# A change to a kernel

A Trainium2 kernel in raw Bass. Each change is traced through the code before it is run; then its result is given, and at the end why.

## The inputs

The reference program's inputs, by name, type and shape:

~~~text
L0_attn_x: float32 [2, 1024, 512]
L0_attn_Wq: float32 [512, 512]
L0_attn_bq: float32 [512]
L0_attn_Wk: float32 [512, 512]
L0_attn_bk: float32 [512]
L0_attn_Wv: float32 [512, 512]
L0_attn_bv: float32 [512]
L0_attn_Wo: float32 [512, 512]
L0_attn_bo: float32 [512]
L0_ffn_gate_w: float32 [1792, 512]
L0_ffn_gate_su: float32 [1792, 4]
L0_ffn_gate_sv: float32 [4, 512]
L0_ffn_up_w: float32 [1792, 512]
L0_ffn_up_su: float32 [1792, 4]
L0_ffn_up_sv: float32 [4, 512]
L0_ffn_down_w: float32 [512, 1792]
L0_ffn_down_su: float32 [512, 4]
L0_ffn_down_sv: float32 [4, 1792]
L1_attn_in_proj_w: float32 [10304, 512]
L1_attn_conv_weight: float32 [6144, 4]
L1_attn_conv_bias: float32 [6144]
L1_attn_dt_bias: float32 [64]
L1_attn_A_log: float32 [64]
L1_attn_D: float32 [64]
L1_attn_norm_weight: float32 [4096]
L1_attn_out_proj_w: float32 [512, 4096]
L1_ffn_w_gate_up: float32 [2752, 512]
L1_ffn_w_down: float32 [512, 1376]
~~~

## The kernel

This version passes the check below. Parts that the changes do not touch are left out, as marked.

~~~python
from contextlib import ExitStack
import concourse.bass as bass
from concourse import mybir
ALU = mybir.AluOpType
ACT = mybir.ActivationFunctionType
AX = mybir.AxisListType
F32 = mybir.dt.float32
F32R = mybir.dt.float32r
BF16 = mybir.dt.bfloat16
B, L, D = 2, 1024, 512
P = 128
TT = L // P
KT = D // P
HALF = 512
EPS = 1e-5
NEG = -1e30
AH, HD = 32, 16
QUAD = 4
NQ = AH // QUAD
# ... lines 20 to 26 left out
MH, MP, MN, MG, MK = 64, 64, 128, 8, 4
# ... lines 28 to 32 left out
CPH = HALF // P
# ... lines 34 to 41 left out
def build(nc, x, w_attn, qk_bias, bv, bo, w_ffn0, lr0, lr0_const, w_ffn1,
          w_mamba, w_dt, conv_par, dt_bias, a_log, d_skip, out):
    ctx = ExitStack()
    with ctx:
        def sb(name, shape, dt=F32, stack=ctx):
            return stack.enter_context(nc.sbuf_tensor(name, shape, dt))
        def sem(name):
            return ctx.enter_context(nc.semaphore(name))
        banks = ctx.enter_context(nc.psum_tensor("banks", [P, 8, HALF], F32))
        bank = [banks[:, i, :] for i in range(8)]
        X = sb("X", [P, TT, D])
# ... lines 53 to 58 left out
        after = sb("after", [P, P])
        after_r = sb("after_r", [P, P], F32R)
        quarter = sb("quarter", [P, P])
        half_neg = sb("half_neg", [P, TT])
        stats = sb("stats", [P, 2, TT, 6])
        mv = sb("mv", [P, 2, TT, 2])
        var_eps = sb("var_eps", [P, 2, TT])
        neg_mean = sb("neg_mean", [P, 2, TT])
        rstd = sb("rstd", [P, 2, TT])
        shift = sb("shift", [P, 2, TT])
        with ExitStack() as s:
            sb("under_xn", [P, XN_AT], stack=s)
            xn = sb("xn", [P, 2, D], stack=s)
        with ExitStack() as s:
            sb("under_x_next", [P, TT * AH * VW], stack=s)
            x_next = sb("x_next", [P, TT, D], stack=s)
        with ExitStack() as s:
            V = sb("V", [P, TT, AH, VW], stack=s)
            with ExitStack() as s2:
                stack_q = [sb("stack_q0", [P, QUAD, L], F32R, stack=s2)]
# ... lines 79 to 92 stand in the diff
                mt_hi = sb("mt_hi", [QUAD * TT, P], F32R, stack=s2)
                mt_lo = sb("mt_lo", [QUAD * TT, P], F32R, stack=s2)
                rsum = sb("rsum", [P, CPH, QUAD], stack=s2)
                with ExitStack() as s3:
                    wv_raw = sb("wv_raw", [P, KT, D], stack=s3)
                    wv_hi = sb("wv_hi", [P, KT, D], F32R, stack=s3)
                    wv_lo = sb("wv_lo", [P, KT, D], F32R, stack=s3)
                    bv_sb = sb("bv_sb", [P, D], stack=s3)
                with ExitStack() as s3:
                    stack_q.append(sb("stack_q1", [P, QUAD, L], F32R, stack=s3))
                    stack_k.append(sb("stack_k1", [P, QUAD, L], F32R, stack=s3))
        with ExitStack() as s:
            sb("under_values", [P, TT, AH, VW], stack=s)
            wo_raw = sb("wo_raw", [P, KT, D], stack=s)
            wo_hi = sb("wo_hi", [P, KT, D], F32R, stack=s)
            wo_lo = sb("wo_lo", [P, KT, D], F32R, stack=s)
            bo_sb = sb("bo_sb", [P, D], stack=s)
        with ExitStack() as s:
# ... lines 111 to 118 left out
            sg = sb("sg", [P, 2, HALF], stack=s)
            hf = sb("hf", [P, 2, HALF], stack=s)
            h_hi = [sb(f"h_hi{i}", [P, L], F32R, stack=s) for i in range(2)]
            h_lo = [sb(f"h_lo{i}", [P, L], F32R, stack=s) for i in range(2)]
        with ExitStack() as s:
# ... lines 124 to 126 left out
            with ExitStack() as s2:
# ... lines 128 to 137 left out
                xbc = [sb(f"xbc{i}", [P, CT, HALF], stack=s2) for i in range(2)]
                carry = sb("carry", [P, CT, MK - 1], stack=s2)
                conv = [sb(f"conv{i}", [P, HALF], stack=s2) for i in range(2)]
# ... lines 141 to 165 left out
                ss = sb("ss", [P, 1], stack=s2)
                rg = sb("rg", [P, 1], stack=s2)
                yn = sb("yn", [P, GI], stack=s2)
                yt_hi = sb("yt_hi", [P, XT, P], F32R, stack=s2)
                yt_lo = sb("yt_lo", [P, XT, P], F32R, stack=s2)
        consts_ready = sem("consts_ready")
        phase_end = sem("phase_end")
        held_waits = sem("held_waits")
        x_in = [sem("x_in0"), sem("x_in1")]
        x_kept = [sem("x_kept0"), sem("x_kept1")]
        out_done = [sem("out_done0"), sem("out_done1")]
        var_ready, rstd_ready = [sem("post_var"), sem("pre_var")], [sem("post_rstd"), sem("pre_rstd")]
        y_normed, x_added = sem("y_normed"), sem("x_added")
        xn_ready, xt_done, xt_hi, xt_free = (sem(n) for n in ("xn_ready", "xt_done", "xt_hi", "xt_free"))
        wv_in, wv_ready, v_used = sem("wv_in"), sem("wv_ready"), sem("v_used")
        wo_in, wo_ready, at_done, at_hi, at_free, o_done, o_free = (
            sem(n) for n in ("wo_in", "wo_ready", "at_done", "at_hi", "at_free", "o_done", "o_free"))
        wqk_in, wqk_ready, wqk_used = sem("wqk_in"), sem("wqk_ready"), sem("wqk_used")
        ring_done, ring_free = sem("ring_done"), sem("ring_free")
        part_hi_ready, part_lo_ready = sem("part_hi_ready"), sem("part_lo_ready")
        stacked = [[sem(f"stacked{par}_{h}") for h in range(QUAD)] for par in range(2)]
        ones_rows = sem("ones_rows")
        mx_ready, mask_built = sem("mx_ready"), sem("mask_built")
        mt_ready, mt_in = sem("mt_ready"), sem("mt_in")
        st_done = [sem("st_done0"), sem("st_done1")]
        exp_done = [sem("exp_done0"), sem("exp_done1")]
        masked = [sem("masked0"), sem("masked1")]
        pv_done, ot_ready, o_zero = sem("pv_done"), sem("ot_ready"), sem("o_zero")
        F = [{n: sem(f"{n}_{i}") for n in (
            "raw_in0", "raw_in1", "lr_const", "lr_zero", "lr_ready", "lr_done", "weff", "w_ready", "g_done", "u_done", "sg_done",
            "hf_done", "hi_done", "h_ready", "dn_done", "dn_used")}
            for i in range(2)]
        dt_turned_mm, dt_turned_ready = sem("dt_turned_mm"), sem("dt_turned_ready")
        dt_w_in, dt_w_ready, dt_mm, dt_sum, dt_soft, dt_a, dt_cs, dt_exp = (
            sem(n) for n in ("dt_w_in", "dt_w_ready", "dt_mm", "dt_sum", "dt_soft", "dt_a", "dt_cs", "dt_exp"))
        m_raw_in = [sem("m_raw_in0"), sem("m_raw_in1")]
        m_hi, m_split, cpar_in = sem("m_hi"), sem("m_split"), sem("cpar_in")
        gt_ready, m_zero = sem("gt_ready"), sem("m_zero")
        proj_done, gate_done = sem("proj_done"), sem("gate_done")
        pre_ready, conv_ready, cth_ready, xbc_ready = (
            sem(n) for n in ("pre_ready", "conv_ready", "cth_ready", "xbc_ready"))
        gate_th, gate_used = sem("gate_th"), sem("gate_used")
        xtr_done, x_tm_ready = sem("xtr_done"), sem("x_tm_ready")
        bc_done, bc_ready = sem("bc_done"), sem("bc_ready")
        au_ready, d_done, decay_ready, m_ready = (sem(n) for n in ("au_ready", "d_done", "decay_ready", "m_ready"))
        pool_x = sem("pool_x")
        inter_done, inter_used, intra_done, y_ready = (
            sem(n) for n in ("inter_done", "inter_used", "intra_done", "y_ready"))
        ss_ready, rg_ready, yn_ready = sem("ss_ready"), sem("rg_ready"), sem("yn_ready")
        yt_done, yt_hi_ready, yt_ready, mo_done, mo_used = (
            sem(n) for n in ("yt_done", "yt_hi_ready", "yt_ready", "mo_done", "mo_used"))
        st_mm, state_ready, state_dec = sem("st_mm"), sem("state_ready"), sem("state_dec")
# ... lines 218 to 221 left out
        def held(eng, semaphore, value):
            eng.wait_ge(semaphore, value)
            eng.sem_inc(held_waits, 1)
        def leave(eng, b, phase):
            eng.drain().then_inc(phase_end, 1)
        def enter(eng, b, phase):
            held(eng, phase_end, START + b * (5 * PHASES) + 5 * phase)
        STEPS = [(s, (j,)) for s in range(2) for j in range(CPH * (s + 1))]
        PIECES = [(h, i, s, min((i + 1) * P - s * HALF, HALF), s == i // CPH)
                  for h in range(QUAD) for i in range(TT) for s in range(i // CPH + 1)]
        NS, NP = len(STEPS), len(PIECES)
        def blocks(n):
            s, keys = STEPS[n]
            at, out = 0, []
            for j in keys:
                lo = max(j * P - s * HALF, 0)
                out.append((j, lo, at, HALF - lo))
                at += HALF - lo
            return out
# ... lines 241 to 249 stand in the diff
                for _ in range(count):
                    if pieces:
                        yield "piece", *pieces.pop(0)
            def project(f, use):
                yield "proj", f, use, 0
                yield "proj", f, use, 1
                yield "proj_hi", f, use
# ... lines 257 to 283 stand in the diff
                        yield "score", t, n, q
                        turning = n == NS - 2 and q < 2 and t + 1 < NQ
                        if n == NS - 2 and q == 1 and t + 1 < NQ:
                            yield "maxima", t + 1
                            yield "maxima_out", t + 1
                        yield from some(0 if turning else 2 if n in (2, 3) and q == 0 else 1)
                    if n > 0:
                        yield "values", t, n - 1
                    if n == 1 and t > 0:
                        yield "turn", t - 1, 1
                        yield "turn_out", t - 1, 1
# ... lines 295 to 302 stand in the diff
        ORDER = list(attention_order())
        RING_USES = [o for o in ORDER if o[0] in ("piece", "values_in", "maxima", "turn") or o[0] == "proj" and o[3] == 0]
        RING_ENDS = [o[:3] for o in ORDER if o[0] in ("piece", "values_in", "maxima", "turn") or o[0] == "proj" and o[3]]
        RING = len(RING_ENDS)
        FREED = {"piece": "piece", "values_in": "values_out", "turn": "turn_out"}
        FREES = [o for o in ORDER if o[0] in FREED.values()]
        FREE = len(FREES)
        def release(use):
            kind, *arg = use
            if kind == "proj":
                return "part_lo_ready", 4 * arg[0] + arg[1] + 1, ORDER.index(("proj_lo", *arg[:2]))
            if kind == "maxima":
                return "mt_ready", arg[0] + 1, ORDER.index(("maxima_out", *arg))
            end = (FREED[kind], *arg)
            return "ring_free", FREES.index(end) + 1, ORDER.index(end)
        def ring_banks():
            last, bank_of, before = {}, {}, {}
            for use in RING_USES:
                started_at = ORDER.index(use)
# ... lines 322 to 324 left out
                bank_of[use[:3]], before[use[:3]] = k, last.get(k)
                last[k] = release(use)
# ... lines 327 to 329 left out
        RING_BANK, BEFORE, FIRST_SCORES = ring_banks()
        FREE_COUNTS = {"part_lo_ready": (part_lo_ready, 16), "mt_ready": (mt_ready, NQ), "ring_free": (ring_free, FREE)}
# ... lines 332 to 343 left out
        def m_uses(last):
            uses = []
            for c in range(TT):
                s = c // CPH
                if not (last and s == 1):
                    uses += [("proj", s * CT + ft) for ft in PROJ_AT[c % CPH]]
                uses.append(("gate", c))
            return uses
        @block.sync
        def _(sp):
            sp.wait_ge(consts_ready, 1)
            def x_half(row, h):
                return x[row].rearrange("(t p) d -> p t d", p=P)[:, h * CPH:(h + 1) * CPH, :]
            for h in range(2):
                sp.dma_start(x_next[:, h * CPH:(h + 1) * CPH, :], x_half(0, h)).then_inc(x_in[h], 16)
            with sp.Fori(0, B) as b:
                enter(sp, b, ATT)
                def load_qk(f):
                    if f > 0:
                        held(sp, wqk_ready, b * 8 + 2 * f)
                    if f > 1:
                        held(sp, part_lo_ready, b * 16 + 4 * (f - 1))
                    sp.dma_start(wqk_raw[:], w_attn[KT + 2 * f:KT + 2 * f + 2].rearrange("n p c -> p n c")
                                 ).then_inc(wqk_in, 16)
                    sp.dma_start(qk_b[:, f % 2, :], qk_bias[f]).then_inc(wqk_in, 16)
                def stack(t):
                    f, par = t // 2, t % 2
                    held(sp, part_hi_ready, b * 16 + 4 * f + 4)
                    held(sp, part_lo_ready, b * 16 + 4 * f + 4)
                    if t >= 4:
                        held(sp, pv_done, b * (NQ * NS) + (t - 3) * NS)
                    for h in range(QUAD):
                        src = slice(HD * (QUAD * par + h), HD * (QUAD * par + h + 1))
                        for dst, which, parts in ((stack_q[f % 2], 0, (part_hi, part_hi, part_lo)),
                                                  (stack_k[f % 2], 1, (part_hi, part_lo, part_hi))):
# ... lines 379 to 385 stand in the diff
                        at = 64 * (t % 2) + ROWS + r
                        sp.dma_start(stack_q[t // 2 % 2][at:at + 1, :, :].bitcast(F32),
                                     part[:].bitcast(F32)).then_inc(mt_in, 16)
                def ones_in(buf):
                    for row in (ROWS, ROWS + 1, 64 + ROWS, 64 + ROWS + 1):
                        sp.dma_start(stack_k[buf][row:row + 1, :, :].bitcast(F32), ones[0:QUAD * TT, :]
                                     ).then_inc(ones_rows, 16)
                load_qk(0)
                sp.dma_start(wv_raw[:], w_attn[0:KT].rearrange("n p c -> p n c")).then_inc(wv_in, 16)
                sp.dma_start(bv_sb[:], bv).then_inc(wv_in, 16)
# ... lines 396 to 421 stand in the diff
                def ffn_loads(i, w, n, lowrank):
                    f = F[i]
                    def load(p, par, first=False, split=None):
                        t = p * 2 + par
                        if not first:
                            held(sp, f["w_ready"], (b * n + t) * 3 - 3 if split is None else b * n * 3 + split)
                        sp.dma_start(f_raw[par][:], w[t].rearrange("m p c -> p m c")).then_inc(f[f"raw_in{par}"], 16)
                        if lowrank:
                            for at in STACK_AT:
                                sp.dma_start(lr_raw[par][at:at + RANK, :], lr0[t]).then_inc(f[f"raw_in{par}"], 16)
                    load(0, 0, True)
                    load(0, 1, True)
                    if i == 1:
                        for h in range(2):
                            sp.dma_start(x_next[:, h * CPH:(h + 1) * CPH, :], x_half(B - 1, h)).then_inc(x_in[h], 16)
                    for par in range(2):
                        load(1, par, split=w_place(par, 2) + 1)
# ... lines 439 to 449 left out
                for dst, src in ((wdt_raw[:], w_dt), (dtb[:], dt_bias), (alog[:], a_log), (dsk[:], d_skip)):
                    sp.dma_start(dst, src).then_inc(dt_w_in, 16)
                leave(sp, b, STEPS_DT)
                def m_load(g, at, use, first=False):
                    if not first:
                        held(sp, m_split, b * (MG * W_PER_G) + use - 1)
# ... lines 456 to 479 left out
        def _(pe):
            pe.wait_ge(consts_ready, 1)
            def three(dst, a_hi, a_lo, w_hi, w_lo, kt, first, last):
                pe.matmul(dst, a_hi(kt), w_hi(kt), start=first, stop=False)
                pe.matmul(dst, a_lo(kt), w_hi(kt), start=False, stop=False)
                return pe.matmul(dst, a_hi(kt), w_lo(kt), start=False, stop=last)
            def tokens(dst, i, w_hi, w_lo, cols=None):
# ... lines 487 to 491 left out
            def features(dst, w_hi, w_lo, s):
                tok = slice(s * HALF, (s + 1) * HALF)
# ... lines 494 to 497 left out
            def norm_turn(e, e_in_row, tiles):
                for i in tiles:
                    src = xn_of(e_in_row, i // CPH)
# ... lines 501 to 503 left out
                    for k in range(KT):
                        r = pe.transpose(bank[4 + i % 2][:, k * P:(k + 1) * P], src[:, i % 2, k * P:(k + 1) * P],
# ... lines 506 to 509 left out
            def factor(b, n, p, par, m, first=False):
# ... lines 511 to 515 left out
                if not (first and m < 2):
# ... lines 517 to 632 left out
            with pe.Fori(0, B) as b:
# ... lines 634 to 636 left out
                def bank_free(freed):
                    if freed is not None:
                        semaphore, per_row = FREE_COUNTS[freed[0]]
                        pe.wait_ge(semaphore, b * per_row + freed[1])
                for what, *arg in ORDER:
                    use = (what, *arg[:2])
                    if what == "proj":
                        f, use_f, part = arg
                        which, tok = use_f // 2, slice(use_f % 2 * HALF, (use_f % 2 + 1) * HALF)
                        if use_f == 0 and part == 0:
                            pe.wait_ge(wqk_ready, b * 8 + 2 * f + 2)
                        if part == 0:
                            bank_free(BEFORE[use])
                        for kt in (2 * part, 2 * part + 1):
                            r = three(bank[RING_BANK[use]][:], lambda k: wqk_hi[:, which, k * P:(k + 1) * P],
                                      lambda k: wqk_lo[:, which, k * P:(k + 1) * P],
                                      lambda k: xhi[:, k, tok], lambda k: xlo[:, k, tok], kt, kt == 0, kt == KT - 1)
                        if part:
                            r.then_inc(ring_done, 1)
                    elif what == "values_in":
                        i, = arg
                        if i == 0:
                            pe.wait_ge(wv_ready, b + 1)
                        bank_free(BEFORE[use])
                        tokens(bank[RING_BANK[use]][:], i, wv_hi, wv_lo).then_inc(ring_done, 1)
                    elif what == "piece":
                        t, n = arg
                        h, i, s, cols, _ = PIECES[n]
                        base, buf = 64 * (t % 2), t // 2 % 2
                        if i == 0:
                            pe.wait_ge(stacked[t % 2][h], (b * (NQ // 2) + t // 2 + 1) * STACKED)
                        bank_free(BEFORE[use])
                        pe.matmul(bank[RING_BANK[use]][:, 0:cols], stack_q[buf][base:base + ROWS, h, i * P:(i + 1) * P],
                                  stack_k[buf][base:base + ROWS, h, s * HALF:s * HALF + cols],
                                  start=True, stop=True).then_inc(ring_done, 1)
                    elif what == "maxima":
                        t, = arg
                        pe.wait_ge(mx_ready, b * NQ + t + 1)
                        bank_free(BEFORE[use])
                        pe.transpose(bank[RING_BANK[use]][0:QUAD * TT, 0:P], mx[:, 0, :], ident[:]
                                     ).then_inc(ring_done, 1)
                    elif what == "score":
                        t, n, h = arg
                        s = STEPS[n][0]
                        base, buf = 64 * (t % 2), t // 2 % 2
                        it = b * (NQ * NS) + (t * NS + n)
                        if n == 0 and h == 0 and t % 2 == 0 and t < 4:
                            pe.wait_ge(ones_rows, b * (16 * 8) + 16 * 4 * (t // 2 + 1))
                        if n == 0 and h == 0:
                            pe.wait_ge(mt_in, START + (b * NQ + t + 1) * 32)
                        if n == 0 and t == 0:
# ... lines 688 to 690 left out
                        for j, lo, at, w in blocks(n):
                            r = pe.matmul(bank[h][:, at:at + w],
                                          stack_k[buf][base:base + ROWS + 2, h, j * P:(j + 1) * P],
                                          stack_q[buf][base:base + ROWS + 2, h, s * HALF + lo:(s + 1) * HALF],
# ... lines 695 to 697 left out
                    elif what == "values":
                        t, n = arg
                        s, keys = STEPS[n]
                        it = b * (NQ * NS) + (t * NS + n)
                        if keys[0] == 0:
                            pe.wait_ge(ot_ready, START + b * (2 * NQ) + 2 * t + s)
                        for p in range(2):
                            if keys[-1] * P >= s * HALF:
                                pe.wait_ge(masked[p], b * (NQ * TT) + (t * TT + keys[-1] + 1))
                            else:
                                pe.wait_ge(exp_done[p], START + it + 1)
                        for j, lo, at, w in blocks(n):
                            for h in range(QUAD):
                                r = pe.matmul(bank[6][32 * h:32 * h + VW, lo:HALF], V[:, j, QUAD * t + h, :],
                                              probs[n % 2][:, h, at:at + w], start=j == 0,
# ... lines 713 to 715 left out
                    elif what == "turn":
                        t, s = arg
                        pe.wait_ge(ot_ready, START + b * (2 * NQ) + 2 * t + s + 1)
                        bank_free(BEFORE[use])
                        for k in range(CPH):
                            r = pe.transpose(bank[RING_BANK[use]][:, k * P:(k + 1) * P], ot[:, k * P:(k + 1) * P], ident[:])
# ... lines 722 to 749 left out
                def steps_in(s):
                    tok = slice(s * HALF, (s + 1) * HALF)
# ... lines 752 to 765 left out
                def project(g, s, ft):
                    pe.wait_ge(m_split, b * (MG * W_PER_G) + g * W_PER_G + (ft + 1))
                    features(bank[ft % 2][:], wx_hi[:, ft, :], wx_lo[:, ft, :], s).then_inc(proj_done, 1)
                def bank_read(g, at, uses):
# ... lines 770 to 774 left out
                    if kind == "proj":
# ... lines 776 to 798 left out
                def m_group(g, first, last):
                    uses = m_uses(last)
                    at = 0
                    for c in range(TT):
                        it = (b * MG + g) * TT + c
                        s, ck = c // CPH, slice(c % CPH * P, (c % CPH + 1) * P)
                        start = first and c == 0
# ... lines 806 to 820 left out
                        while uses[at][0] == "proj":
# ... lines 822 to 869 left out
                for ft in range(CT):
# ... lines 871 to 874 left out
                    project(0, 0, ft)
# ... lines 876 to 900 left out
        def _(act):
            act.wait_ge(consts_ready, 1)
            def turned(src):
                return src.rearrange("p (k t) -> p k t", t=P)
# ... lines 905 to 910 left out
            def normed_x(e, e_in_row, tiles):
                src = x_next if e_in_row == 0 else X
                last = tiles[0]
                for i in (*tiles, None):
                    if i is not None:
# ... lines 916 to 920 left out
                        act.activation(dst[:, i % 2, :], src[:, i, :], ACT.Identity, scale=rstd[:, PRE, i:i + 1],
# ... lines 922 to 926 left out
            def ffn(b, i, n):
# ... lines 928 to 932 left out
                def hidden_hi(t, par, s, middle=False):
# ... lines 934 to 937 left out
                    act.copy(h_hi[par][:, s * HALF:(s + 1) * HALF], hf[:, s, :]).then_inc(f["hi_done"], 1)
# ... lines 939 to 966 left out
                    gated(d, 1)
                    hidden_hi(d, d % 2, 1)
                else:
                    e = b * 4 + 4
                    normed_x(e, 0, (0, 1))
                    gated(c, 1)
                    hidden_hi(c, c % 2, 1)
                    normed_x(e, 0, (2, 3))
                    gated(d, 1)
                    hidden_hi(d, d % 2, 1)
                    normed_x(e, 0, half(1))
            normed_x(0, 0, range(TT))
            with act.Fori(0, B) as b:
                enter(act, b, ATT)
                for what, *arg in ORDER:
                    if what == "proj_hi":
                        f, use = arg
# ... lines 984 to 998 stand in the diff
                        w = sum(width for _, _, _, width in blocks(n))
# ... lines 1000 to 1005 stand in the diff
                leave(act, b, ATT)
                enter(act, b, PROJ)
                for i in range(TT):
                    act.wait_ge(at_done, b * TT + i + 1)
                    act.copy(xhi[:, :, i * P:(i + 1) * P], turned(bank[2 + i % 2])).then_inc(at_hi, 1)
                leave(act, b, PROJ)
                normed_y(b * 4 + 0, half(0))
                normed_x(b * 4 + 1, 1, half(0))
                ffn(b, 0, NF0)
                leave(act, b, FFN0)
                normed_x(b * 4 + 2, 2, half(0))
                enter(act, b, STEPS_DT)
                def split_hi(dst, n, g):
                    act.wait_ge(m_raw_in[n % 2], (b * (MG * W_PER_G // 2) + g * (W_PER_G // 2) + n // 2) * 16 + 16)
                    raw = m_raw[:, n % 2, :]
                    if n >= CT + KT:
                        col = CT * (MK + 1) + (n - CT - KT)
# ... lines 1023 to 1025 left out
                def before_conv(src, pi, n, s, first=False):
                    ft, par = n % CT, n % 2
                    act.wait_ge(proj_done, pi + 1)
                    if not first:
                        act.wait_ge(xbc_ready, pi - 1)
                    if not s:
                        act.copy(carry[:, ft, :], src[:, HALF - MK + 1:HALF])
                    o = ft * (MK + 1)
                    act.activation(conv[par][:], src, ACT.Identity, scale=cpar[:, o + MK - 1:o + MK],
# ... lines 1035 to 1047 left out
                def m_group(g, first, last):
# ... lines 1049 to 1058 left out
                    for c in range(TT):
                        it = (b * MG + g) * TT + c
                        start = first and c == 0
# ... lines 1062 to 1070 left out
                        while uses[at][0] == "proj":
# ... lines 1072 to 1096 left out
                        for h in range(HPG):
                            own = slice(h * MP, (h + 1) * MP)
                            r = act.activation(yv[:, own], bank[6][:, own], ACT.Identity, scale=gt[:, EC, c, h:h + 1])
# ... lines 1100 to 1168 left out
                for h in range(2):
                    act.wait_ge(x_added, START + ((b * 4 + 3) * TT + (h + 1) * CPH))
                    own = slice(h * CPH, (h + 1) * CPH)
                    act.dma_start(out[b].rearrange("(t p) d -> p t d", p=P)[:, own, :], X[:, own, :]
                                  ).then_inc(out_done[h], 16)
        @block.vector
        def _(dve):
            dve.wait_ge(consts_ready, 1)
            def stats_of(kind, src, i):
                dve.bn_stats(stats[:, kind, i, :], src[:, i, :])
            def moments(kind, h):
                own = slice(h * CPH, (h + 1) * CPH)
# ... lines 1181 to 1184 left out
                dve.tensor_scalar(neg_mean[:, kind, own], mv[:, kind, own, 0], -1.0, None, ALU.mult)
                dve.tensor_scalar(var_eps[:, kind, own], mv[:, kind, own, 1], EPS, None, ALU.add)
                dve.drain().then_inc(var_ready[kind], 1)
            def moments_y(h, tiles=None):
                dve.drain()
                for i in half(h) if tiles is None else tiles:
                    stats_of(POST, Y, i)
                moments(POST, h)
            def moments_x(e, h):
                for i in half(h):
                    dve.wait_ge(x_added, START + (e * TT + i + 1))
                    stats_of(PRE, X, i)
# ... lines 1197 to 1202 left out
            def add_y(e, tiles):
                for i in tiles:
                    dve.wait_ge(y_normed, e * TT + i + 1)
                    dve.tensor_tensor(X[:, i, :], X[:, i, :], Y[:, i, :], ALU.add).then_inc(x_added, 1)
# ... lines 1207 to 1212 left out
            def ffn(b, i, n, lowrank):
# ... lines 1214 to 1220 left out
                def hidden_lo(t, par, s, middle=False):
                    it = b * n * 2 + (t * 2 + s if middle else g_place(n, t, s))
                    dve.wait_ge(f["hi_done"], it + 1)
                    cols = slice(s * HALF, (s + 1) * HALF)
                    dve.tensor_tensor(h_lo[par][:, cols], hf[:, s, :], h_hi[par][:, cols].bitcast(F32),
# ... lines 1226 to 1249 left out
                if i == 0:
                    dve.wait_ge(x_kept[1], b * 16 + 16)
# ... lines 1252 to 1313 left out
                    norm_lo(e, (4,))
                    gather(d, 4)
                    norm_lo(e, (5,))
                    gather(d, 6)
            for h in range(2):
                dve.wait_ge(x_in[h], 16)
                for i in half(h):
                    stats_of(PRE, x_next, i)
                moments(PRE, h)
            norm_lo(0, range(TT))
            with dve.Fori(0, B) as b:
                enter(dve, b, ATT)
                dve.memset(bank[6], 0.0).then_inc(o_zero, 1)
                dve.memset(V[:, :, :, HD:VW], 1.0)
                held(dve, mask_built, b + 1)
                for what, *arg in ORDER:
                    if what == "proj_lo":
# ... lines 1331 to 1339 stand in the diff
                        if i == 0:
                            dve.wait_ge(wv_in, b * 32 + 32)
                        dve.wait_ge(ring_done, b * RING + RING_ENDS.index(("values_in", i)) + 1)
                        dve.tensor_tensor(V[:, i, :, 0:HD], bank[RING_BANK["values_in", i]].rearrange("p (h d) -> p h d", d=HD),
                                          bv_sb[:].rearrange("p (h d) -> p h d", d=HD), ALU.add
                                          ).then_inc(ring_free, 1)
                        if i == TT - 1:
                            dve.drain().then_inc(v_used, 1)
                    elif what == "piece":
                        t, n = arg
                        h, i, s, cols, diag = PIECES[n]
                        src, col = bank[RING_BANK["piece", t, n]][:, 0:cols], mx[:, s, h * TT + i:h * TT + i + 1]
                        done = b * RING + RING_ENDS.index(("piece", t, n)) + 1
                        if diag:
                            held(dve, ring_done, done)
                            dve.tensor_tensor_reduce(out=src, in0=src, in1=mask_qk[:, HALF - cols:HALF], scale=1.0,
                                                     scalar=NEG, op0=ALU.add, op1=ALU.max, accum_out=col
                                                     ).then_inc(ring_free, 1)
                        else:
                            dve.wait_ge(ring_done, done)
                            dve.tensor_reduce(col, src, AX.X, ALU.max).then_inc(ring_free, 1)
                    elif what == "maxima":
# ... lines 1362 to 1365 left out
                    elif what == "maxima_out":
                        t, = arg
                        dve.wait_ge(ring_done, b * RING + RING_ENDS.index(("maxima", t)) + 1)
                        dve.wait_ge(mt_in, START + (b * NQ + t) * 32)
                        src = bank[RING_BANK["maxima", t]][0:QUAD * TT, 0:P]
                        dve.tensor_scalar(mt_hi[:], src, -1.0, None, ALU.mult)
                        dve.drain()
                        dve.scalar_tensor_tensor(out=mt_lo[:], in0=src, scalar=-1.0, in1=mt_hi[:].bitcast(F32),
                                                 op0=ALU.mult, op1=ALU.subtract
                                                 ).then_inc(mt_ready, 1)
                    elif what == "values":
                        t, n = arg
                        s, keys = STEPS[n]
                        if keys[-1] == CPH * (s + 1) - 1:
                            dve.wait_ge(pv_done, b * (NQ * NS) + (t * NS + n) + 1)
                            dve.tensor_copy(ot[:], bank[6]).then_inc(ot_ready, 1)
                    elif what == "turn_out":
                        t, s = arg
                        dve.wait_ge(ring_done, b * RING + RING_ENDS.index(("turn", t, s)) + 1)
                        o = bank[RING_BANK["turn", t, s]].rearrange("p (k h r) -> p k h r", k=CPH, h=QUAD)
                        dve.reciprocal(rsum[:], o[:, :, :, HD])
                        dve.drain()
                        cols = slice(t * QUAD * HD, (t + 1) * QUAD * HD)
                        dst = Y[:, s * CPH:(s + 1) * CPH, cols].rearrange("p k (h d) -> p k h d", d=HD)
                        dve.tensor_tensor(dst, o[:, :, :, 0:HD],
                                          rsum[:].unsqueeze(3).broadcast_to([P, CPH, QUAD, HD]), ALU.mult
# ... lines 1392 to 1425 left out
                def convolve(src, pi, n, s):
                    ft, par = n % CT, n % 2
                    dve.wait_ge(pre_ready, pi + 1)
                    for k in range(MK - 1):
# ... lines 1430 to 1434 left out
                        rest = conv[par][:, lag:HALF]
                        r = dve.scalar_tensor_tensor(out=rest, in0=src[:, 0:HALF - lag], scalar=cpar[:, o:o + 1],
# ... lines 1437 to 1456 left out
                def gather(it, c, first=False):
                    dve.wait_ge(mo_done, START + it + 1)
                    if first:
# ... lines 1460 to 1470 left out
                def m_group(g, first, last):
# ... lines 1472 to 1477 left out
                    for c in range(TT):
                        it = (b * MG + g) * TT + c
                        start = first and c == 0
# ... lines 1481 to 1483 left out
                        while uses[at][0] == "proj":
# ... lines 1485 to 1515 left out
                        if not start:
                            gather(it - 1, (c - 1) % TT, first)
# ... lines 1518 to 1529 left out
                def steps_copy(s):
                    dve.wait_ge(dt_turned_mm, b * 2 + s + 1)
                    dve.tensor_copy(dt_turned[:, s * HALF:(s + 1) * HALF], bank[6 + s][0:MH, :]
# ... lines 1533 to 1595 left out
        def _(pool):
# ... lines 1597 to 1601 left out
            def select(m, src, op, p_step, x_step, fill):
                pool.affine_select(out=m[:], in_=src[:], compare_op=op, fill=fill, base=0,
# ... lines 1604 to 1617 left out
            def root(kind, e, h):
                own = slice(h * CPH, (h + 1) * CPH)
                pool.wait_ge(var_ready[kind], e * 2 + h + 1)
                pool.tensor_tensor(rstd[:, kind, own], var_eps[:, kind, own], half_neg[:, 0:CPH], ALU.pow)
                pool.drain()
                pool.tensor_tensor(shift[:, kind, own], neg_mean[:, kind, own], rstd[:, kind, own], ALU.mult
                                   ).then_inc(rstd_ready[kind], 1)
            def add_y(e, tiles):
                for i in tiles:
                    pool.wait_ge(y_normed, e * TT + i + 1)
                    pool.tensor_tensor(X[:, i, :], X[:, i, :], Y[:, i, :], ALU.add).then_inc(x_added, 1)
# ... lines 1629 to 1650 left out
            def ffn(b, i, n, lowrank):
# ... lines 1652 to 1659 left out
                def split_tile(p, par, read=None):
                    t = p * 2 + par
                    for m in range(3):
                        if m == 0:
                            held(pool, f["u_done"], b * n * 2 + (t * 2 - 2 if read is None else read))
# ... lines 1665 to 1699 left out
            with pool.Fori(0, B) as b:
# ... lines 1701 to 1703 left out
                pool.affine_select(out=mask_qk[:, HALF - P:HALF], in_=mask_qk[:, HALF - P:HALF],
                                   compare_op=ALU.is_ge, fill=NEG, base=0, pattern=[[-1, P]],
                                   channel_multiplier=1).then_inc(mask_built, 1)
                for what, *arg in ORDER:
                    if what == "proj" and arg[1:] == [0, 0]:
                        f = arg[0]
                        held(pool, wqk_in, (b * (NQ // 2) + f + 1) * 32)
                        if f > 0:
                            held(pool, ring_done, b * RING + RING_ENDS.index(("proj", f - 1, 3)) + 1)
                        split(wqk_hi[:], wqk_lo[:], wqk_raw[:]).then_inc(wqk_ready, 2)
                    elif what == "values_in" and arg == [0]:
                        held(pool, wv_in, b * 32 + 32)
                        split(wv_hi[:], wv_lo[:], wv_raw[:]).then_inc(wv_ready, 1)
                    elif what == "score" and arg[2] % 2:
                        t, n, p = arg[0], arg[1], arg[2] // 2
                        for j, lo, at, w in blocks(n):
                            if j * P < STEPS[n][0] * HALF:
                                continue
                            if at == 0:
                                held(pool, exp_done[p], START + b * (NQ * NS) + (t * NS + n) + 1)
                            own = probs[n % 2][:, 2 * p:2 * p + 2, at:at + P]
                            pool.affine_select(out=own, in_=own, compare_op=ALU.is_ge, fill=0.0, base=0,
                                               pattern=[[0, 2], [1, P]], channel_multiplier=-1
                                               ).then_inc(masked[p], 1)
                        if (t, n, p) == (NQ - 1, NS // 2, 0):
# ... lines 1729 to 1735 left out
                pool.wait_ge(x_kept[0], b * 16 + 16)
# ... lines 1737 to 1760 left out
                def m_group(g, first, last):
                    sm = (b * MG + g) * (TT - 1)
                    for c in range(TT):
# ... lines 1764 to 1776 left out
                        if c == 0 and not first:
# ... lines 1778 to 1835 left out
def kernel(**inputs):
    import numpy as np
    import concourse.bacc as bacc
    from concourse.bass_utils import run_bass_kernel_spmd as run
# ... lines 1840 to 1868 left out
    proj = a["L1_attn_in_proj_w"]
# ... lines 1870 to 1873 left out
    xbc_w = channels(proj[inner:2 * inner + 2 * gn])
    arrays["w_mamba"] = np.concatenate([
        by_out(xbc_w.reshape(-1, D)).reshape(MG, CT, P, D),
        proj[:inner].reshape(MG, GI, KT, P).transpose(0, 2, 3, 1),
        a["L1_attn_out_proj_w"].T.reshape(MG, XT, P, D)], 1)
    arrays["w_dt"] = proj[-MH:].T.reshape(KT, P, MH).transpose(1, 0, 2)
# ... lines 1880 to 1895 left out
~~~

## The check

Each version is built for the chip and then run in the instruction-level simulator with its race detector on. The run must end, and the outputs must be finite and agree with the reference within bounds. A version can fail by a data race, a semaphore race, a deadlock, NaN or inf, wrong values, a read of memory that it has not written, or a refusal by the build. The simulator fills memory that was never written with NaN and refuses most reads of bytes that still belong to an earlier tile.

## Change 1, to the kernel above

~~~diff
--- before.py
+++ after.py
@@ -79,14 +79,16 @@
                 stack_k = [sb("stack_k0", [P, QUAD, L], F32R, stack=s2)]
                 part_hi = [sb("part_hi", [P, 2, L], F32R, stack=s2)[:]]
                 part_lo = [sb("part_lo", [P, 2, L], F32R, stack=s2)[:]]
-                for part, h in ((part_hi, 0), (part_lo, 1)):
-                    own = X[:, h * CPH:(h + 1) * CPH, :].rearrange("p (w u) d -> p w (u d)", w=2)
-                    part.append(own.bitcast(F32R))
                 wqk_raw = sb("wqk_raw", [P, 2, D], stack=s2)
                 wqk_hi = sb("wqk_hi", [P, 2, D], F32R, stack=s2)
                 wqk_lo = sb("wqk_lo", [P, 2, D], F32R, stack=s2)
                 qk_b = sb("qk_b", [P, 2, 2], stack=s2)
                 probs = [sb(f"probs{i}", [P, QUAD, HALF], stack=s2) for i in range(2)]
+                for part, h in ((part_hi, 0), (part_lo, 1)):
+                    part.append(probs[h][:].rearrange("p (w u) d -> p w (u d)", w=2).bitcast(F32R))
+                    part.append(part[0])
+                    own = X[:, h * CPH:(h + 1) * CPH, :].rearrange("p (w u) d -> p w (u d)", w=2)
+                    part.append(own.bitcast(F32R))
                 ot = sb("ot", [P, HALF], stack=s2)
                 mask_qk = sb("mask_qk", [P, HALF], stack=s2)
                 mx = sb("mx", [P, 2, QUAD * TT], stack=s2)
@@ -241,9 +243,7 @@
         STACKED = 16 * 6
         AHEAD = 6
         MAIN_BANKS, FIRST_BANKS = (4, 5, 7), (4, 5, 7, 0, 1, 2, 3)
-        PROJ_STEPS = {(0, 1): (1, 2), (0, 3): (1, 3)}
-        for t, f in ((1, 2), (3, 3)):
-            PROJ_STEPS.update({(t, 2 * use + 1): (f, use) for use in range(4)})
+        PER_BLOCK = 4
         def attention_order():
             pieces = [(t, n) for t in range(NQ) for n in range(NP)]
             def some(count):
@@ -257,27 +257,30 @@
                 yield "proj_lo", f, use
             for use in range(4):
                 yield from project(0, use)
-            for i in range(2):
+            for i in range(3):
                 yield "values_in", i
                 yield "values_out", i
-            for n in range(NP):
-                if n % 6 == 3 and n < 36:
-                    yield "values_in", 2 + n // 6
-                if n % 6 == 2 and 2 < n < 42:
-                    yield "values_out", 1 + n // 6
-                if n in (36, 40, 43, 46):
-                    yield "proj", 1, int(n > 40), int(n in (40, 46))
-                if n in (40, 46):
-                    yield "proj_hi", 1, int(n > 40)
-                if n == 45:
-                    yield "proj_lo", 1, 0
-                yield from some(1)
-            yield "maxima", 0
-            yield from some(2)
-            yield "maxima_out", 0
-            yield from some(2)
-            yield "proj_lo", 1, 1
-            yield from some(AHEAD - 4)
+            blocks_left = [("values", 3), (1, 0), ("values", 4), (1, 1), ("values", 5), (1, 2), ("values", 6), (1, 3),
+                           ("values", 7), (2, 0), (2, 1), (2, 2), (2, 3), None, (3, 0), (3, 1), (3, 2), (3, 3)]
+            for block_ in blocks_left:
+                if block_ is None:
+                    yield "maxima", 0
+                    yield from some(2)
+                    yield "maxima_out", 0
+                    yield from some(AHEAD - 2)
+                    continue
+                first, second = block_
+                values = first == "values"
+                if values:
+                    yield "values_in", second
+                else:
+                    yield "proj", first, second, 0
+                    yield "proj", first, second, 1
+                    yield "proj_hi", first, second
+                count = min(PER_BLOCK, len(pieces) - (NQ - 1) * NP) if len(pieces) > (NQ - 1) * NP else 0
+                yield from some(min(count, 2))
+                yield ("values_out", second) if values else ("proj_lo", first, second)
+                yield from some(count - min(count, 2))
             for t in range(NQ):
                 for n in range(NS):
                     for q in range(QUAD):
@@ -295,8 +298,6 @@
                     if n == 7:
                         yield "turn", t, 0
                         yield "turn_out", t, 0
-                    if (t, n) in PROJ_STEPS:
-                        yield from project(*PROJ_STEPS[t, n])
                 yield "values", t, NS - 1
             yield "turn", NQ - 1, 1
             yield "turn_out", NQ - 1, 1
@@ -379,7 +380,7 @@
                             for r, part in enumerate(parts):
                                 at = 64 * par + HD * r
                                 sp.dma_start(dst[at:at + HD, h, :].bitcast(F32),
-                                             part[f % 2][src, which, :].bitcast(F32)).then_inc(stacked[par][h], 16)
+                                             part[f][src, which, :].bitcast(F32)).then_inc(stacked[par][h], 16)
                 def put_maxima(t):
                     held(sp, mt_ready, b * NQ + t + 1)
                     for r, part in ((0, mt_hi), (1, mt_lo)):
@@ -396,26 +397,27 @@
                 ones_in(0)
                 load_qk(1)
                 stack(0)
+                load_qk(2)
                 stack(1)
-                put_maxima(0)
-                load_qk(2)
+                load_qk(3)
                 held(sp, v_used, b + 1)
                 ones_in(1)
                 stack(2)
-                put_maxima(1)
-                load_qk(3)
-                for t in range(2, NQ):
-                    if t + 1 < NQ:
-                        stack(t + 1)
+                stack(3)
+                put_maxima(0)
+                for t in range(1, NQ):
                     put_maxima(t)
+                    if t + 3 < NQ:
+                        stack(t + 3)
+                    if t + 3 == NQ - 1:
+                        for par in range(2):
+                            for h in range(QUAD):
+                                held(sp, stacked[par][h], (b + 1) * (NQ // 2 * STACKED))
+                        for h in range(2):
+                            sp.dma_start(X[:, h * CPH:(h + 1) * CPH, :], x_half(b, h)).then_inc(x_kept[h], 16)
                 held(sp, pv_done, b * (NQ * NS) + (NQ - 2) * NS)
                 sp.dma_start(wo_raw[:], w_attn[3 * KT:4 * KT].rearrange("n p c -> p n c")).then_inc(wo_in, 16)
                 sp.dma_start(bo_sb[:], bo).then_inc(wo_in, 16)
-                for par in range(2):
-                    for h in range(QUAD):
-                        held(sp, stacked[par][h], (b + 1) * (NQ // 2 * STACKED))
-                for h in range(2):
-                    sp.dma_start(X[:, h * CPH:(h + 1) * CPH, :], x_half(b, h)).then_inc(x_kept[h], 16)
                 leave(sp, b, ATT)
                 enter(sp, b, PROJ)
                 leave(sp, b, PROJ)
@@ -984,15 +986,15 @@
                         which, s = use // 2, use % 2
                         if use == 0:
                             act.wait_ge(wqk_in, (b * (NQ // 2) + f + 1) * 32)
-                        if use == 0 and f > 1:
+                        if use == 0 and f == 2:
                             for par in range(2):
                                 for h in range(QUAD):
-                                    act.wait_ge(stacked[par][h], (b * (NQ // 2) + f - 1) * STACKED)
-                        if use == 0 and f == 1:
+                                    act.wait_ge(stacked[par][h], (b * (NQ // 2) + 1) * STACKED)
+                        if use == 0 and f == 3:
                             for h in range(2):
                                 act.wait_ge(out_done[h], START + b * 16)
                         act.wait_ge(ring_done, b * RING + RING_ENDS.index(("proj", f, use)) + 1)
-                        act.activation(part_hi[f % 2][:, which, s * HALF:(s + 1) * HALF], bank[RING_BANK["proj", f, use]],
+                        act.activation(part_hi[f][:, which, s * HALF:(s + 1) * HALF], bank[RING_BANK["proj", f, use]],
                                        ACT.Identity, bias=qk_b[:, f % 2, which:which + 1]).then_inc(part_hi_ready, 1)
                     elif what == "score" and arg[2] % 2:
                         t, n, p = arg[0], arg[1], arg[2] // 2
@@ -1000,6 +1002,10 @@
                         it = b * (NQ * NS) + (t * NS + n)
                         if p == 0 and (t > 0 or n >= 2):
                             act.wait_ge(pv_done, it - 1)
+                        if t == 0 and n < 2 and p == 0:
+                            for par in range(2):
+                                for h in range(QUAD):
+                                    act.wait_ge(stacked[par][h], (b * (NQ // 2) + 2) * STACKED)
                         act.wait_ge(st_done[p], it + 1)
                         act.activation(probs[n % 2][:, 2 * p:2 * p + 2, 0:w], banks[:, 2 * p:2 * p + 2, 0:w],
                                        ACT.Exp, scale=1.0 / HD ** 0.5).then_inc(exp_done[p], 1)
@@ -1331,9 +1337,9 @@
                         f, use = arg
                         which, cols = use // 2, slice(use % 2 * HALF, (use % 2 + 1) * HALF)
                         dve.wait_ge(part_hi_ready, b * 16 + 4 * f + use + 1)
-                        dve.scalar_tensor_tensor(out=part_lo[f % 2][:, which, cols], in0=bank[RING_BANK["proj", f, use]],
+                        dve.scalar_tensor_tensor(out=part_lo[f][:, which, cols], in0=bank[RING_BANK["proj", f, use]],
                                                  scalar=qk_b[:, f % 2, which:which + 1],
-                                                 in1=part_hi[f % 2][:, which, cols].bitcast(F32),
+                                                 in1=part_hi[f][:, which, cols].bitcast(F32),
                                                  op0=ALU.add, op1=ALU.subtract).then_inc(part_lo_ready, 1)
                     elif what == "values_out":
                         i, = arg
~~~

### Trace

1. Hunks in order.
 - Buffers: `part_hi`/`part_lo` become four-entry lists, own buffer, `probs[0]`/`probs[1]` view, own buffer again, X view.
 - Order constants: `PROJ_STEPS` goes and `PER_BLOCK = 4` comes.
 - `attention_order`: all projections move ahead of the scores, and the in-loop projections go.
 - SP: `part[f]`; loads and stacks reordered; `put_maxima(0)` after `stack(3)`; X reload after `stack(7)`.
 - ACT: `stacked` waits for f == 2, `out_done` for f == 3, a new `stacked` wait before the first exponentials.
 - DVE: `part_lo[f]`, `part_hi[f]`.

2. Shapes. `probs[h]` is [128, 4, 512] F32. The rearrange with w=2 gives [128, 2, 1024], the shape of `part_hi[0]`. Nothing is allocated: the loop only makes views, so addresses and space stay. ACT and DVE write SBUF F32R views, and SP reads them through `.bitcast(F32)`. Both are legal.

3. Order, run by hand. Each h has 4 + 8 = 12 pieces, so NP = 48; NS = 4 + 8 = 12. `pieces` starts at 8·48 = 384 and the floor is 336. Blocks one to twelve pop 4 each, 48 in all; block thirteen, (2, 3), has count 0. At `None` the t=0 pieces are finished: maxima 0, two pieces of t=1, `maxima_out`, four more, leaving 330. The four (3, use) blocks then add none. values_in 0 to 7 and every (f, use) occur once, and AHEAD = 6 pieces are ahead as the loop expects.

4. Does mx survive the two t=1 pieces between maxima 0 and its output? DVE waits on `ring_done` for the piece, whose count follows maxima 0's transpose on PE, so the transpose has read `mx` before DVE writes it.

5. Ring counts. PE walks ORDER and increments `ring_done` at the second half of each proj, which matches RING_ENDS. DVE's `ring_free` increments follow FREES, also derived from ORDER. Both adapt to the new order. Bank choice (lines 322-329) and the wait at the first score (688-690) are left out; `release` gives the order index of each ending, and every ending here comes within two pieces of its use, with seven banks available.

6. Weights. `load_qk(2)` needs `wqk_ready` 4 and `part_lo_ready` 4. The first is the pool's split of f=1, which needs load 1 and ring_done of proj (0, 3). The second means that qk_b slot 0 has been used. `load_qk(3)` needs 6 and 8: split 2 and all of f=1. PE reaches that with t=0 pieces, which need only `stack(0)`, issued earlier. No cycle.

7. Can SP's later order block? `stack(2)` follows `v_used`, which comes from values_out 7 in block nine; PE and DVE reach that without maxima 0 on its way to `mt_in`. `stack(3)` needs f=1 only. `put_maxima(0)` needs all t=0 pieces. In the loop t=1 issues `stack(4)` with pv_done 12, t=2 `stack(5)` with 24, t=3 `stack(6)` with 36, t=4 `stack(7)` with 48. Pieces of t=4 are first wanted during score t=2, after pv_done 12 and mt_ready 2. Pieces of t=7 are first wanted during t=5, and `stack(7)` needs values only through t=3. `put_maxima(5)` waits behind `stack(7)` and its completion, neither of which needs score 5. No cycle.

8. Buffer reuse, f=0 to f=2. ACT at f == 2 waits for every `stacked` at b·4+1 multiples, thus stacks 0 and 1 have read `part_hi[0]` and `part_lo[0]`. DVE's write follows `part_hi_ready` from that same ACT. Covered.

9. f=1 in probs. ACT writes `probs[0]` and DVE `probs[1]`; stacks 2 and 3 read them. Score n=0 overwrites `probs[0]` and n=1 `probs[1]`. The added wait covers `t == 0 and n < 2 and p == 0` at (b·4+2)·96; p=1 follows on the ACT queue. `stack(4)` cannot inflate that count, because it waits for pv_done 12. The row before used probs only in attention, closed by `leave`/`enter`.

10. f=3 in X. ACT waits both `out_done` before its first write; DVE's second half follows `part_hi_ready`. Stacks 6 and 7 read X; the reload waits for (b+1)·4·96 on all eight semaphores. Dropping the wait for stacked at f=3 is sound, since X is touched by f=3 only. The pool lines 1729-1735 are left out, but the reload now comes earlier, not later.

11. Stack destinations. `stack(4)` writes buffer 0, rows of t=0; pv_done 12 puts scores of t=0 behind it. `put_maxima(4)` follows `stack(4)`. `stack_q1` overlays wv, and `v_used` follows the last value product and a DVE drain. The wo load at pv_done 72 covers buffer 0, last used at t=5.

12. Can `stacked` at 96 be met by mixed increments? `stack(2)` adds to `stacked[0][h]`, `stack(3)` to `stacked[1][h]`. At `v_used` 34 pieces are behind DVE, so h=0 to 2 of `stack(0)` have been waited for, but h=3 (pieces 36 to 47) has not; nor has any of `stack(1)`. Formerly `put_maxima` separated these. The Trainium skill's DMA page says completion is not FIFO per issuing engine, so on the chip the counts could in principle mix. This one does not close on a printed wait.

13. How much weight does that carry? All these DMAs are on SP's one queue, with `load_qk(3)`, eight blocks of PE work and `v_used` between stacks 1 and 2. The checked kernel has the same shape in `ones_rows`: PE waits for 64 at t=0, while `ones_in(1)` follows `ones_in(0)` with no printed wait on the first four, yet it passes. That suggests, without proving it, that the detector takes increments from one queue in order or judges by the run. Step 12 remains the main risk.

14. Weighing: values, NaN, space and deadlock all close. The riskiest new data access is f=1 living in probs, closed by `act.wait_ge(stacked[par][h], (b * (NQ // 2) + 2) * STACKED)`. The possible fault is a semaphore race on `stacked`, not certain on any schedule seen. The forecast is a pass, with C as the alternative.

Verdict before the run: it passes the check (chance of passing: 60 in 100).

### Result

The version failed with a semaphore race.

~~~text
SemaphoreRace: SP (I-200) increments semaphore 140:stacked1_0 from 96 to 112 and is not ordered after Activation (I-9477)'s wait for it >= 96, which can be met by SP (I-126) (incremented it to 16), SP (I-127) (incremented it to 32), SP (I-128) (incremented it to 48), SP (I-129) (incremented it to 64), SP (I-130) (incremented it to 80), SP (I-131) (incremented it to 96) and also by SP (I-127) (incremented it to 32), SP (I-128) (incremented it to 48), SP (I-129) (incremented it to 64), SP (I-130) (incremented it to 80), SP (I-131) (incremented it to 96) and this update: on hardware the wait may pass after either.
~~~

## Trying a fix

Step 12 found it: `stack(3)`, I-200, can top up ACT's f == 2 wait for `stacked1_0` >= 96 before I-126 to I-131 of `stack(1)` finish. `ones_in(1)` has the same slip; each needs a wait for the earlier increments.

~~~diff
--- before.py
+++ after.py
@@ -375,4 +375,6 @@
                         held(sp, pv_done, b * (NQ * NS) + (t - 3) * NS)
                     for h in range(QUAD):
+                        if t > 1:
+                            held(sp, stacked[par][h], (b * (NQ // 2) + f) * STACKED)
                         src = slice(HD * (QUAD * par + h), HD * (QUAD * par + h + 1))
                         for dst, which, parts in ((stack_q[f % 2], 0, (part_hi, part_hi, part_lo)),
@@ -402,4 +404,5 @@
                 load_qk(3)
                 held(sp, v_used, b + 1)
+                held(sp, ones_rows, b * (16 * 8) + 16 * 4)
                 ones_in(1)
                 stack(2)
~~~

SP now sees all six earlier increments of `stacked[par][h]` before it adds to that semaphore, so every wait at a multiple of 96 counts only completed stacks. The same holds for `ones_rows` at 64. Both waits need only DMAs already issued, so they add no cycle, and no space is used. The remaining risk is a second fault in the new use of `probs` or X, or in left-out lines; the printed waits close those accesses. Chance of passing: 79 in 100.

The patched version passed the check.

The run confirms that holding each stack for the earlier six increments ends the report; the patched version was not run on a chip. The patch cures the fault and keeps the early projections. From t=2 on, SP holds before each head. At t=4 and t=5 the hold repeats an order that the Activation engine's wait for 192 already gives. The `ones_rows` hold was not tested alone, and the kernel passed without it before the change. The try was wrong to give `ones_in(1)` the same slip. `load_qk(1)` is issued behind `ones_in(0)`, and SP's hold for `wqk_ready` in `load_qk(2)` needs that load complete. The load runs on all sixteen engines, and each engine's increment lands only after its earlier writes, so the increments of `ones_in(0)` have landed. The holds of `stack(2)` repeat an order that `load_qk(2)` and the hold in `load_qk(3)` give in the same way.

## Why change 1 failed

A wait for a count is safe from a further increment if that increment is ordered after the wait or after the increments that the wait counted. The Trainium skill's DMA page supplies the reason: completion is not FIFO per issuing engine. Before the change, `put_maxima(1)` held for the t=1 maxima, hence for PE's waits on `stack(1)`, before `stack(3)`. On a chip, `part_hi[0]` could be overwritten under a late read.

The trace in hindsight. Step 13 went wrong. Step 12 had the mixed count and the missing `put_maxima` hold, but step 13 set it aside because `ones_rows` "has the same shape", and guessed that increments from one queue may count in order. The DMA page cited in step 12 denies that order. The likeness was false: `load_qk(1)`, issued behind `ones_in(0)` and proved complete by SP's `wqk_ready` hold, orders the first four `ones_rows` increments before `ones_in(1)`. The load behind `stack(1)` is `load_qk(3)`, and nothing that SP waits for before `stack(3)` needs it complete.

Step 8 was false: it took `(b * (NQ // 2) + 1) * STACKED` as proof that stacks 0 and 1 had been read. Step 12 never named that wait as the one to be fooled. By the same argument `stack(3)` exposes PE's t=1 wait for head 0.

Step 11 checked the destinations of the late stacks, not their counts. At `pv_done` 36 and 48 PE has reached only six pieces of t=4 and t=5, all of h=0. The holds in the patched version cover the counts of the late stacks.

To carry over. When DMAs sharing a counting semaphore are issued earlier, list for each wait every increment that can be in flight, and require each one that the wait does not count to be ordered after the wait or after the increments that it counts. Issue order on SP alone does not supply that.
